# A change to a kernel

A Trainium2 kernel in Tile for eight cores. Each change is traced through the code before it is run; then its result is given, and at the end why.

## The inputs

From the reference program:

~~~python
kernel_name = 'mk_flamingo_gated_d1_seqx_r8_91030b'
~~~

The reference program's inputs, by name, type and shape, before any split over the cores:

~~~text
x: bfloat16 [16, 256, 128]
ctx_512: bfloat16 [16, 1601, 64]
g_xattn: bfloat16 [1]
g_ffn: bfloat16 [1]
L0_xattn_Wk: bfloat16 [128, 128]
L0_xattn_bk: bfloat16 [128]
L0_xattn_Wq: bfloat16 [128, 128]
L0_xattn_bq: bfloat16 [128]
L0_xattn_Wv: bfloat16 [128, 128]
L0_xattn_bv: bfloat16 [128]
L0_xattn_Wck: bfloat16 [64, 128]
L0_xattn_bck: bfloat16 [128]
L0_xattn_Wcq: bfloat16 [128, 128]
L0_xattn_bcq: bfloat16 [128]
L0_xattn_Wcv: bfloat16 [64, 128]
L0_xattn_bcv: bfloat16 [128]
L0_xattn_Wp: bfloat16 [128, 128]
L0_xattn_bp: bfloat16 [128]
L0_ffn_rw1: bfloat16 [128, 512]
L0_ffn_rb1: bfloat16 [512]
L0_ffn_rw2: bfloat16 [512, 8]
L0_ffn_rb2: bfloat16 [8]
L0_ffn_w1: bfloat16 [8, 128, 512]
L0_ffn_b1: bfloat16 [8, 512]
L0_ffn_w2: bfloat16 [8, 512, 128]
L0_ffn_b2: bfloat16 [8, 128]
~~~

## The kernel

This version passes the check below. Parts that the changes do not touch are left out, as marked.

~~~python
import contextlib
from collections import deque
import concourse.bass as bass
import concourse.tile as tile
from concourse import mybir
BF = mybir.dt.bfloat16
F32 = mybir.dt.float32
I32 = mybir.dt.int32
ALU = mybir.AluOpType
ACT = mybir.ActivationFunctionType
AX = mybir.AxisListType
PSUM = bass.MemoryType.PSUM
MESH = ("core_a", "core_b", "hbm")
H, D, C, T = 16, 8, 128, 256
NB = 2
UB = 12
LAG = 2
SC = 1.0 / (8.0 ** 0.5)
SAFE = 70.0
def input_shard_spec():
    return {"x": (MESH, None, None), "ctx_512": (MESH, None, None)}
def kernel(tc, ins, outs):
    nc = tc.nc
    out = outs[0]
    V, S, G, PE, SP = nc.vector, nc.scalar, nc.gpsimd, nc.tensor, nc.sync
    with contextlib.ExitStack() as st:
        cp = st.enter_context(tc.tile_pool(name="const", bufs=1))
        wk = st.enter_context(tc.tile_pool(name="work", bufs=2))
        pp = st.enter_context(tc.tile_pool(name="probs", bufs=8))
        hp = st.enter_context(tc.tile_pool(name="hp", bufs=5))
        pa = st.enter_context(tc.tile_pool(name="pa", bufs=1, space=PSUM))
        banks = {nm: pa.tile([128, 512], F32, name=nm) for nm in ("acc", "bg")}
        slots = {"acc": (3, 144), "bg": (1, 512)}
        ps_stack = contextlib.ExitStack()
        ps = ps_stack.enter_context(tc.tile_pool(name="ps", bufs=2, space=PSUM))
        def sc_tile(name):
            return ps.tile([128, UB, 128], F32, name=name, tag="sc")
        def carve(bank, shape, dt, slot=0):
            w = slots[bank][1]
            lo = slot * w
# ... lines 41 to 51 left out
            return ap
        def bg_tile(shape, dt, name):
            return carve("bg", shape, dt)
        def acc_tile(shape, dt, slot):
            return carve("acc", shape, dt, slot)
        x_sb = cp.tile([128, 4, C], BF, name="x_sb")
        x_v = ins["x"][:].rearrange("b s c -> (b s) c").rearrange("(t p) c -> p t c", p=128)
        ctx = [cp.tile([128, 13, 64], BF, name=f"ctx{b}") for b in range(NB)]
        Wckv = cp.tile([128, 2, 256], BF, name="Wckv")
        def load_ctx(b, eng):
            eng.dma_start(out=ctx[b][:, 0:12, :], in_=ins["ctx_512"][b, 0:1536, :].rearrange("(p k) c -> p k c", k=12))
        def load_ctx_tail(b, eng):
            eng.dma_start(out=ctx[b][0:65, 12, :], in_=ins["ctx_512"][b, 1536:1601, :])
        def load_w(nm, eng, rows=128, cols=128):
            t = cp.tile([rows, cols], BF, name="w_" + nm)
            eng.dma_start(out=t[:], in_=ins[nm][:, :])
            return t
        def load_col(nm, eng):
            t = cp.tile([128, 1], BF, name="c_" + nm)
            eng.dma_start(out=t[:], in_=ins[nm][:].unsqueeze(1))
            return t
        SP.dma_start(out=x_sb[:, 0, :], in_=x_v[:, 0, :])
        load_ctx(0, SP)
        warm = cp.tile([128, 1], F32, name="warm")
# ... lines 76 to 97 left out
        g2 = cp.tile([128, 2], BF, name="g2")
        SP.dma_start(out=g2[:, 0:1], in_=ins["g_xattn"][:].unsqueeze(0).broadcast_to([128, 1]))
        SP.dma_start(out=g2[:, 1:2], in_=ins["g_ffn"][:].unsqueeze(0).broadcast_to([128, 1]))
        bp = cp.tile([1, 128], BF, name="bp")
        SP.dma_start(out=bp[:], in_=ins["L0_xattn_bp"][:].unsqueeze(0))
        rb2 = cp.tile([1, 8], BF, name="rb2")
        SP.dma_start(out=rb2[:], in_=ins["L0_ffn_rb2"][:].unsqueeze(0))
        b2 = cp.tile([8, 128], BF, name="b2")
        SP.dma_start(out=b2[:], in_=ins["L0_ffn_b2"][:, :])
        w1raw = cp.tile([128, 9, 512], BF, name="w1raw")
        w127 = cp.tile([128, 9, 512], BF, name="w127")
# ... lines 109 to 112 left out
        w2 = cp.tile([128, 8, 4, C], BF, name="w2")
        for e in range(8):
            SP.dma_start(out=w2[:, e], in_=ins["L0_ffn_w2"][e].rearrange("(k p) c -> p k c", p=128))
        rw2 = cp.tile([128, 4, 8], BF, name="rw2")
        SP.dma_start(out=rw2[:], in_=ins["L0_ffn_rw2"][:].rearrange("(k p) e -> p k e", p=128))
        hmask = cp.tile([128, H], F32, name="hmask")
        G.memset(hmask[:], 1.0)
        G.affine_select(out=hmask[:], in_=hmask[:], pattern=[[-8, H]], compare_op=ALU.is_ge, fill=0.0, base=0, channel_multiplier=1)
        G.affine_select(out=hmask[:], in_=hmask[:], pattern=[[8, H]], compare_op=ALU.is_ge, fill=0.0, base=7, channel_multiplier=-1)
        hm = cp.tile([128, H, 128], BF, name="hm")
        for h0 in range(0, H, 8):
            S.copy(out=hm[:, h0:h0 + 8, :], in_=hmask[:, h0:h0 + 8].unsqueeze(2).broadcast_to([128, 8, 128]))
        hmb = cp.tile([128, H], BF, name="hmb")
        ident = cp.tile([128, 128], BF, name="ident")
        V.memset(ident[:], 1.0)
        G.affine_select(out=ident[:], in_=ident[:], pattern=[[-1, 128]], compare_op=ALU.is_equal, fill=0.0, base=0, channel_multiplier=1)
        zer = cp.tile([128, 512], BF, name="zer")
        V.memset(zer[:], 0.0)
        ones1 = cp.tile([1, 128], BF, name="ones1")
        G.memset(ones1[:], 1.0)
        twos1 = cp.tile([1, 128], BF, name="twos1")
        G.memset(twos1[:], 2.0)
        v9c_all = cp.tile([128, NB * 12, H, 9], BF, name="v9c")
        v9c = [v9c_all[:, 12 * b:12 * b + 12] for b in range(NB)]
        v9s = cp.tile([128, 4, H, 9], BF, name="v9s")
        v9t = [cp.tile([128, 8, 2, 9], BF, name=f"v9t{b}") for b in range(NB)]
        v9l = [cp.tile([16, H, 9], BF, name=f"v9l{b}") for b in range(NB)]
# ... lines 140 to 147 left out
        yfix = cp.tile([128, 4 * H, 8], BF, name="yfix")
        G.memset(yfix[:], 0.0)
        fixm = cp.tile([128, C], I32, name="fixm")
        G.memset(fixm[:], 0)
        causal = cp.tile([128, 2, 256], F32, name="causal")
        G.memset(causal[:], 0.0)
        for u in range(2):
            G.affine_select(out=causal[:, u, :], in_=causal[:, u, :], pattern=[[-1, 256]], compare_op=ALU.is_ge, fill=-1e30, base=128 * u, channel_multiplier=1)
        def ln_parts(src, dst, n, tagp):
            mv = cp.tile([128, n, 2], F32, name=tagp + "mv")
            var = cp.tile([128, n], F32, name=tagp + "var")
            y = cp.tile([128, n], F32, name=tagp + "y")
            tmp = cp.tile([128, n], F32, name=tagp + "tmp")
            sts = cp.tile([128, n, 6], F32, name=tagp + "st")
            def stats():
                for t in range(n):
                    V.bn_stats(out=sts[:, t, :], in_=src(t))
                for t in range(n):
                    V.bn_aggr(out=mv[:, t, :], in_=sts[:, t, :])
            def guess():
                V.tensor_scalar(out=var[:], in0=mv[:, :, 1], scalar1=1e-5, scalar2=None, op0=ALU.add)
                V.tensor_scalar(out=y[:].bitcast(I32), in0=var[:].bitcast(I32), scalar1=1, scalar2=None, op0=ALU.logical_shift_right)
                V.tensor_scalar(out=y[:].bitcast(I32), in0=y[:].bitcast(I32), scalar1=-1, scalar2=0x5F3759DF, op0=ALU.mult, op1=ALU.add)
            def newton():
                V.tensor_mul(out=tmp[:], in0=y[:], in1=y[:])
                V.scalar_tensor_tensor(out=tmp[:], in0=tmp[:], scalar=-0.5, in1=var[:], op0=ALU.mult, op1=ALU.mult)
                V.scalar_tensor_tensor(out=y[:], in0=tmp[:], scalar=1.5, in1=y[:], op0=ALU.add, op1=ALU.mult)
            def norm():
                for t in range(n):
                    V.tensor_scalar(out=dst(t), in0=src(t), scalar1=mv[:, t, 0:1], scalar2=y[:, t:t + 1], op0=ALU.subtract, op1=ALU.mult)
            return [stats, lambda: [guess(), newton()], newton, norm]
        def layer_norm(src, dst, n, tagp):
            for f in ln_parts(src, dst, n, tagp):
                f()
        xn = cp.tile([128, 4, C], BF, name="xn")
        xT = cp.tile([128, 512], BF, name="xT")
        bias_f = {}
        def fcol(nm, col):
            t = cp.tile([128, 1], F32, name="f_" + nm)
            V.tensor_copy(out=t[:], in_=col[:])
            bias_f[nm] = t
        kT = cp.tile([128, 512], BF, name="kT")
        qT = cp.tile([128, 512], BF, name="qT")
        cqT = cp.tile([128, 512], BF, name="cqT")
        cqbd = [cp.tile([128, H, 128], BF, name=f"cqbd{t}") for t in range(4)]
        qbd = [cp.tile([128, H, 128], BF, name=f"qbd{t}") for t in range(4)]
        def transpose_x(t0, n):
            p = bg_tile([128, n * 128], BF, "ptx")
            for t in range(t0, t0 + n):
                PE.transpose(out=p[:, (t - t0) * 128:(t - t0 + 1) * 128], in_=xn[:, t, :], identity=ident[:])
            V.tensor_copy(out=xT[:, t0 * 128:(t0 + n) * 128], in_=p)
        def proj(W, bias, dst, lo, n):
            p = bg_tile([128, 512], F32, "pproj")
            PE.matmul(p[:, 0:n], W[:], xT[:, lo:lo + n], start=True, stop=True)
            V.tensor_scalar(out=dst[:, lo:lo + n], in0=p[:, 0:n], scalar1=bias_f[bias][:], scalar2=None, op0=ALU.add)
        def blockdiag(dst, src, t, h0, n):
            V.tensor_tensor(out=dst[t][:, h0:h0 + n, :], in0=src[:, t * 128:(t + 1) * 128].unsqueeze(1).broadcast_to([128, n, 128]), in1=hm[:, h0:h0 + n, :], op=ALU.mult)
        def vproj():
            p = bg_tile([128, 4, 128], F32, "pv")
            for t in range(4):
                PE.matmul(p[:, t, :], xT[:, t * 128:(t + 1) * 128], Wv[:], start=True, stop=True)
            V.tensor_copy(out=v9s[:, :, :, 0:8], in_=p.rearrange("p t (h d) -> p t h d", d=8))
        cT_all = cp.tile([128, NB, 7 * 128], BF, name="cT")
        cT = [cT_all[:, b, :].rearrange("p (m f) -> p m f", f=128) for b in range(NB)]
        ckT_all = cp.tile([128, NB, 1601], BF, name="ckT")
        ckT = [ckT_all[:, b, :] for b in range(NB)]
        klbd = [cp.tile([128, H], BF, name=f"klbd{b}") for b in range(NB)]
        Pm = [cp.tile([16, 256], BF, name=f"Pm{b}") for b in range(NB)]
        def copy(eng, out, in_):
            if eng is S:
                S.copy(out=out, in_=in_)
            else:
                eng.tensor_copy(out=out, in_=in_)
        def ctx_tr(b, pt, eng):
            for m in range(6):
                PE.transpose(out=pt[:, m, :], in_=ctx[b][:, 2 * m:2 * m + 2, :].rearrange("p k c -> p (k c)"), identity=ident[:])
            if b:
                PE.transpose(out=pt[0:64, 6, 0:65], in_=ctx[b][0:65, 12, :], identity=ident[0:65, 0:65])
            copy(eng, cT[b][:, 0:6, :], pt[:, 0:6, :])
            if b:
                copy(eng, cT[b][0:64, 6, 0:65], pt[0:64, 6, 0:65])
        def ctx_k(b, lo, hi, p, eng):
            a = lo
            while a < hi:
                hf, m = divmod(a, 6)
                w = min(4, hi - a, 6 - m)
                PE.matmul(p[:, (a - lo) * 128:(a - lo + w) * 128], Wckv[:, hf, 0:128], cT[b][:, m:m + w, :], start=True, stop=True)
                a += w
            o = ckT[b][:, lo * 128:hi * 128]
            if eng is S:
                S.activation(out=o, in_=p[:, 0:(hi - lo) * 128], func=ACT.Identity, bias=bias_f["bck"][:])
            else:
                V.tensor_scalar(out=o, in0=p[:, 0:(hi - lo) * 128], scalar1=bias_f["bck"][:], scalar2=None, op0=ALU.add)
        def ctx_v(b, j0):
            p = bg_tile([128, 4, 128], F32, "pcv")
            for j in range(j0, j0 + 4):
                hf, m = divmod(j, 6)
                PE.matmul(p[:, j - j0, :], cT[b][:, m, :], Wckv[:, hf, 128:256], start=True, stop=True)
            V.tensor_copy(out=v9c[b][:, j0:j0 + 4, :, 0:8], in_=p.rearrange("p j (h d) -> p j h d", d=8))
        def ctx_tr_tail(b):
            pt = bg_tile([128, 128], BF, "ptt")
            PE.transpose(out=pt[0:64, 0:65], in_=ctx[b][0:65, 12, :], identity=ident[0:65, 0:65])
            V.tensor_copy(out=cT[b][0:64, 6, 0:65], in_=pt[0:64, 0:65])
        cls = [cp.tile([64, 16], BF, name=f"cl{b}") for b in range(NB)]
        def ctx_last(b):
            V.tensor_copy(out=cls[b][:], in_=cT[b][0:64, 6, 64:65].broadcast_to([64, 16]))
        def ctx_tail(b):
# ... lines 255 to 265 left out
            klf = wk.tile([128, 1], F32, name="klf", tag="klf")
            V.tensor_copy(out=klf[:], in_=ckT[b][:, 1600:1601])
            V.tensor_scalar(out=klbd[b][:], in0=hmask[:], scalar1=klf[:], scalar2=None, op0=ALU.mult)
        def mini(b):
            p = bg_tile([16, 256], F32, "pmini")
            PE.matmul(p[:], klbd[b][:], cqT[:, b * T:(b + 1) * T], start=True, stop=True)
            S.activation(out=Pm[b][:], in_=p[:], func=ACT.Exp, scale=SC)
        cksq = [cp.tile([128, 1601], BF, name=f"cksq{b}") for b in range(NB)]
        sq = cp.tile([128, 3, 512], BF, name="sq")
        mxs = cp.tile([128, 8, H], BF, name="mxs")
        safe = cp.tile([1, 1], I32, name="safe")
        def square_ctx(b):
            V.tensor_mul(out=cksq[b][:], in0=ckT[b], in1=ckT[b])
        def square_x(*js):
            for i in js:
                src = (kT, cqT, qT)[i]
                V.tensor_mul(out=sq[:, i, :], in0=src[:], in1=src[:])
        def bound_ctx(b):
            p = bg_tile([128, 13, H], F32, "pbc")
            for j in range(13):
                lo = min(j * 128, 1601 - 128)
                PE.matmul(p[:, j, :], cksq[b][:, lo:lo + 128], hmb[:], start=True, stop=True)
            V.tensor_reduce(out=mxs[:, b, :], in_=p.rearrange("p j h -> p h j"), axis=AX.X, op=ALU.max)
        def bound_x():
            p = bg_tile([128, 12, H], F32, "pbx")
            for i in range(3):
                for t in range(4):
                    PE.matmul(p[:, 4 * i + t, :], sq[:, i, t * 128:(t + 1) * 128], hmb[:], start=True, stop=True)
            V.tensor_reduce(out=mxs[:, 2:8, :], in_=p.rearrange("p (g c) h -> p g h c", c=2), axis=AX.X, op=ALU.max)
        col = cp.tile([128, 1], BF, name="col")
        def bound_col():
            p = bg_tile([128, 128], BF, "pbt")
            PE.transpose(out=p, in_=mxs[:].rearrange("p g h -> p (g h)"), identity=ident[:])
            V.tensor_reduce(out=col[:], in_=p, axis=AX.X, op=ALU.max)
        def bound_flag():
            p = bg_tile([1, 128], F32, "pbr")
            PE.matmul(p, col[:], ident[:], start=True, stop=True)
            row = wk.tile([1, 128], F32, name="brow", tag="brow")
            V.tensor_copy(out=row[:], in_=p)
            pr = wk.tile([1, 64], F32, name="bprod", tag="bprod")
            V.tensor_mul(out=pr[:], in0=row[:, 0:64], in1=row[:, 64:128])
            mx = wk.tile([1, 1], F32, name="bmax", tag="bmax")
            V.tensor_reduce(out=mx[:], in_=pr[:], axis=AX.X, op=ALU.max)
            V.tensor_scalar(out=safe[:], in0=mx[:], scalar1=(SAFE / SC) ** 2, scalar2=None, op0=ALU.is_le)
        def true_max_attention():
            V.memset(fixm[:], 1)
            def one(shape, dt, nm):
                return wk.tile(shape, dt, name=nm, tag=nm, bufs=1)
            def flat(ap):
                return ap.rearrange("p a f -> p (a f)")
            with tc.For_i(0, 4 * H, hint_engines=()) as i:
                h, t, b = i % H, i // H, i // (2 * H)
# ... lines 318 to 324 left out
                for kind in ("s", "c"):
                    nk, keys = (13, 1601) if kind == "c" else (2, 256)
                    q = one([128, 128], BF, "qf")
                    V.tensor_mul(out=q[:], in0=(cqT if kind == "c" else qT)[:, bass.ds(t * 128, 128)], in1=flat(hm[:, bass.ds(h, 1), :]))
                    kk = kb if kind == "c" else ks
                    sv = one([128, 1601], F32, "svf")
                    v = one([128, 13, 9], BF, "vf")
                    for lo in range(0, keys, 512):
# ... lines 333 to 335 left out
                        if kind == "s":
                            V.tensor_add(out=sv[:, 0:256], in0=p[:, 0:256], in1=flat(causal[:, bass.ds(t % 2, 1), :]))
                        else:
                            V.tensor_copy(out=sv[:, lo:lo + n], in_=p[:, 0:n])
                    if kind == "s":
                        V.tensor_copy(out=v[:, 0:2, :], in_=v9s[:, bass.ds(b * 2, 2), bass.ds(h, 1), :].rearrange("p j a d -> p j (a d)"))
                    else:
                        p = bg_tile([65, 128], F32, "pf")
                        PE.matmul(p, cb[:], Wckv[0:64, 0, 128:256], start=True, stop=True)
# ... lines 345 to 347 left out
                    m = one([128, 1], F32, "mf")
                    V.tensor_reduce(out=m[:], in_=sv[:, 0:keys], axis=AX.X, op=ALU.max)
                    V.tensor_scalar(out=m[:], in0=m[:], scalar1=-SC, scalar2=None, op0=ALU.mult)
                    P = one([128, 1601], BF, "Pf")
                    S.activation(out=P[:, 0:keys], in_=sv[:, 0:keys], func=ACT.Exp, scale=SC, bias=m[:])
                    PT = one([128, 13, 128], BF, "PTf")
                    for j0 in range(0, nk, 8):
                        p = bg_tile([128, 8, 128], BF, "pf")
                        js = range(j0, min(j0 + 8, nk))
                        for j in js:
                            w = min(128, keys - j * 128)
                            PE.transpose(out=p[0:w, j - j0, :], in_=P[:, j * 128:j * 128 + w], identity=ident[:])
                        full = len([j for j in js if j < 12])
                        V.tensor_copy(out=PT[:, j0:j0 + full, :], in_=p[:, 0:full, :])
                        if js[-1] == 12:
# ... lines 363 to 369 left out
                    y = one([128, 8], F32, "yf" + kind)
                    V.tensor_scalar(out=y[:], in0=o[:, 0:8], scalar1=r[:], scalar2=None, op0=ALU.mult)
                    ys.append(y)
                V.tensor_add(out=flat(yfix[:, bass.ds(i, 1), :]), in0=ys[0][:], in1=ys[1][:])
        tg = cp.tile([128, 2], F32, name="tg")
        def gates():
            S.activation(out=tg[:], in_=g2[:], func=ACT.Tanh)
        w1p = cp.tile([128, 9, 512], BF, name="w1p")
        def prep_w1(e):
            G.tensor_sub(out=w1p[:, e, :], in0=w1raw[:, e, :], in1=w127[:, e, :])
            if e == 8:
                SP.dma_start(out=w1p[127:128, 8, :], in_=ins["L0_ffn_rb1"][:].unsqueeze(0))
            if e == 7:
                SP.dma_start(out=w1p[127:128, 0:8, :], in_=ins["L0_ffn_b1"][:, :].unsqueeze(0))
        crow = cp.tile([1, 128], BF, name="crow")
        bs = cp.tile([128, 1], BF, name="bs")
        def prep_small():
            V.tensor_add(out=bs[:], in0=bv[:], in1=bcv[:])
            V.tensor_scalar(out=htf[:], in0=tg[:, 1:2], scalar1=0.5, scalar2=None, op0=ALU.mult)
        def prep_crow():
            p = bg_tile([1, 128], F32, "pcr")
            PE.matmul(p[:], bs[:], Wp[:], start=True, stop=True)
            V.tensor_add(out=crow[:], in0=p[:], in1=bp[:])
        x2 = cp.tile([128, 4, C], F32, name="x2")
        xn2 = cp.tile([128, 4, C], BF, name="xn2")
        x2T = [cp.tile([128, 128], BF, name=f"x2T{t}") for t in range(4)]
        ysc = {}
        def normalise(t, kind, acc):
            if (t, kind) != (3, "c"):
                raw = wk.tile([128, H, 9], F32, name="raw" + kind, tag="raw" + kind)
                V.tensor_copy(out=raw[:], in_=acc)
                if t < 3:
                    V.memset(acc, 0.0)
                acc = raw[:]
            ysc[t, kind] = acc
        def divide(t, kind):
            acc = ysc[t, kind]
            rec = wk.tile([128, H], F32, name="rec", tag="rec")
            V.reciprocal(out=rec[:], in_=acc[:, :, 8])
            y = wk.tile([128, H, 8], F32, name="y" + kind, tag="y" + kind)
            V.tensor_mul(out=y[:], in0=acc[:, :, 0:8], in1=rec[:].unsqueeze(2).broadcast_to([128, H, 8]))
            ysc[t, kind] = y
        def chain(t):
            st_ = {}
            def a():
                if t < 3:
                    divide(t, "s")
                divide(t, "c")
                y = wk.tile([128, C], BF, name="yb", tag="yb")
                V.tensor_add(out=y[:], in0=ysc[t, "c"][:].rearrange("p h d -> p (h d)"), in1=ysc[t, "s"][:].rearrange("p h d -> p (h d)"))
                V.copy_predicated(out=y[:], mask=fixm[:], data=yfix[:, t * H:(t + 1) * H, :].rearrange("p h d -> p (h d)"))
                st_["y"] = y
            def b():
                pt = bg_tile([128, 128], BF, "pty")
                PE.transpose(out=pt, in_=st_["y"][:], identity=ident[:])
                yT = wk.tile([128, 128], BF, name="yT", tag="yT")
                V.tensor_copy(out=yT[:], in_=pt)
                st_["yT"] = yT
            def c():
                need("crow")
                po = bg_tile([128, 128], F32, "po")
                PE.matmul(po, st_["yT"][:], Wp[:], start=True, stop=False)
                PE.matmul(po, ones1[:], crow[:], start=False, stop=True)
                V.scalar_tensor_tensor(out=x2[:, t, :], in0=po, scalar=tg[:, 0:1], in1=x_sb[:, t, :], op0=ALU.mult, op1=ALU.add)
                lp[0]()
            lp = ln_parts(lambda _: x2[:, t, :], lambda _: xn2[:, t, :], 1, f"ln2{t}")
            def c2():
                lp[1]()
            def c3():
                lp[2]()
                lp[3]()
                V.memset(xn2[:, t, 127:128], 1.0)
            def d():
                p2 = bg_tile([128, 128], BF, "pt2")
                PE.transpose(out=p2, in_=xn2[:, t, :], identity=ident[:])
                V.tensor_copy(out=x2T[t][:], in_=p2)
            return [(a, 0), (b, 1), (c, 1), (c2, 0), (c3, 0), (d, 1)]
        out_sb = cp.tile([128, 4, C], BF, name="out_sb")
        oacc = cp.tile([128, 4, C], F32, name="oacc")
        we = cp.tile([128, 4, 8], F32, name="we")
        htf = cp.tile([128, 1], F32, name="htf")
        def router(t, h, half):
            r = {}
            def a():
                pl = bg_tile([128, 8], F32, "pl")
                for k in range(4):
                    PE.matmul(pl, h()[:, k, :], rw2[:, k, :], start=(k == 0), stop=False)
                PE.matmul(pl, ones1[:] if half == 1.0 else twos1[:], rb2[:], start=False, stop=True)
                lg = wk.tile([128, 8], F32, name="lg", tag="lg")
                V.tensor_copy(out=lg[:], in_=pl)
                mx = wk.tile([128, 8], F32, name="mx", tag="mx")
                V.max(out=mx[:], in_=lg[:])
                dd = wk.tile([128, 1], F32, name="dd", tag="dd")
                V.tensor_sub(out=dd[:], in0=mx[:, 0:1], in1=mx[:, 1:2])
                r.update(lg=lg, mx=mx, dd=dd)
            def b():
                th = wk.tile([128, 1], F32, name="th", tag="th")
                S.activation(out=th[:], in_=r["dd"][:], func=ACT.Tanh, scale=0.5 * half)
                thf = wk.tile([128, 1], F32, name="thf", tag="thf")
                V.tensor_scalar(out=thf[:], in0=th[:], scalar1=tg[:, 1:2], scalar2=None, op0=ALU.mult)
                p2f = wk.tile([128, 1], F32, name="p2f", tag="p2f")
                V.tensor_scalar(out=p2f[:], in0=thf[:], scalar1=-0.5, scalar2=htf[:], op0=ALU.mult, op1=ALU.add)
                wa = wk.tile([128, 8], F32, name="wa", tag="wa")
                wb = wk.tile([128, 8], F32, name="wb", tag="wb")
                V.tensor_scalar(out=wa[:], in0=r["lg"][:], scalar1=r["mx"][:, 1:2], scalar2=p2f[:], op0=ALU.is_ge, op1=ALU.mult)
                V.tensor_scalar(out=wb[:], in0=r["lg"][:], scalar1=r["mx"][:, 0:1], scalar2=thf[:], op0=ALU.is_ge, op1=ALU.mult)
                web = wk.tile([128, 8], BF, name="web", tag="web")
                V.tensor_add(out=web[:], in0=wa[:], in1=wb[:])
                V.tensor_add(out=we[:, t, :], in0=wa[:], in1=wb[:])
                r["web"] = web
            def c():
                pw = bg_tile([8, 128], BF, "pw")
                PE.transpose(out=pw, in_=r["web"][:], identity=ident[:])
                weT = wk.tile([8, 128], BF, name="weT", tag="weT")
                V.tensor_copy(out=weT[:], in_=pw)
                r["weT"] = weT
            def d():
                pq = bg_tile([128, 128], F32, "pq")
                PE.matmul(pq, r["weT"][:], b2[:], start=True, stop=True)
                V.tensor_add(out=oacc[:, t, :], in0=pq, in1=x2[:, t, :] if t < 3 else oacc[:, t, :])
            return [a, b, c, d]
        def router_early(t):
            r = {}
            def hidden():
                p = bg_tile([128, 4, 128], F32, "phe")
                for k in range(4):
                    PE.matmul(p[:, k, :], w1p[:, 8, k * 128:(k + 1) * 128], x2T[t][:], start=True, stop=True)
                r["p"] = p
                mid["v"] = True
            def act():
                r["h"] = hp.tile([128, 4, 128], BF, name="hse", tag="hse", bufs=2)
                th = hp.tile([128, 4, 128], BF, name="tht", tag="tht", bufs=2)
                S.activation(out=th[:], in_=r["p"], func=ACT.Tanh, scale=0.5)
                V.scalar_tensor_tensor(out=r["h"][:], in0=th[:], scalar=1.0, in1=r["p"], op0=ALU.add, op1=ALU.mult)
                mid["v"] = False
            ra, rb, rc, rd = router(t, lambda: r["h"], 0.5)
            return [[(hidden, 1), (act, "pre"), (ra, 1), (rb, "pre"), (rc, 1), (rd, 1)]]
        out_v = out[:].rearrange("b s c -> (b s) c").rearrange("(r t a b) c -> a r t (b c)", r=8, t=4, b=2)
        def gather(t0, n):
            every = cp.tile([64, 8, n, 2 * C], BF, name=f"every{t0}")
            with tc.collective(replica_groups=[list(range(8))], shared_outs=[every[:]], sems=1) as cc:
                (recv,) = cc.sems
                for t in range(n):
                    cc.remote_dma_broadcast_einops(every[:, :, t, :], out_sb[:, t0 + t, :], remote_sem=recv, repeat="R (a b) c -> S a R (b c)", sizes={"a": 64, "b": 2})
                cc.wait_inc(recv, 16 * n, acquire=[every[:]])
            for t in range(n):
                SP.dma_start(out=out_v[:, :, t0 + t, :], in_=every[:, :, t, :])
        bgq = deque()
        cur = deque()
        side = deque()
        done = set()
        clock = {"side": 0}
        mid = {"v": False}
        def add(fn, *args, label=None, w=1):
            bgq.append([(fn, args, label, w)])
        def add_group(fns):
            bgq.append([(f, (), None, w) for f, w in fns])
        def peek():
            if not cur and bgq:
                cur.extend(bgq.popleft())
            return cur[0][3] if cur else None
        def step():
            if peek() is None:
                return 1
            fn, args, label, w = cur.popleft()
            fn(*args)
            if label:
                done.add(label)
            return w
        def pump_pre():
            if peek() == "pre":
                step()
                return True
            return False
        def side_step():
            clock["side"] = 0
            f, w = side.popleft()
            f()
        def pump():
            clock["side"] += 1
            free = "guard" in done and not mid["v"]
            if free and side and side[0][1] and (clock["side"] >= 2 or not (cur or bgq)):
                side_step()
            else:
                for _ in range(2):
                    if peek() == "pre" or step():
                        break
                if free and side and not side[0][1] and not mid["v"]:
                    side_step()
                    return
            if peek() == 0:
                step()
        def flush():
            while cur or bgq or side:
                if side and not mid["v"]:
                    side.popleft()[0]()
                step()
        def need(label):
            while label not in done:
                step()
        def keep_warm(n, src, bank="acc"):
            for _ in range(n):
                PE.matmul(banks[bank][:], zer[:, 0:128], src, start=True, stop=True, skip_group_check=True)
        ms = contextlib.ExitStack()
        ms.enter_context(tc.manual_schedule(engines={mybir.EngineType.PE, mybir.EngineType.Activation, mybir.EngineType.DVE}))
        keep_warm(6, zer[:])
        layer_norm(lambda _: x_sb[:, 0, :], lambda _: xn[:, 0, :], 1, "ln1a")
        pt0 = ps.tile([128, 6, 128], BF, name="pt0", tag="sc")
        for m in range(6):
# ... lines 579 to 584 left out
        pk0 = ps.tile([128, 768], F32, name="pk0", tag="sc")
# ... lines 586 to 589 left out
        PE.matmul(pk0[:, 256:512], Wckv[:, 0, 0:128], cT[0][:, 2:4, :], start=True, stop=True)
        S.activation(out=ckT[0][:, 256:768], in_=pk0[:, 256:768], func=ACT.Identity, bias=bias_f["bck"][:])
        keep_warm(3, cT[0][:, 0:4, :])
        for h0 in range(0, 16, 4):
            blockdiag(cqbd, cqT, 0, h0, 4)
        def bgk():
            return bg_tile([128, 512], F32, "pkh")
        lp = ln_parts(lambda t: x_sb[:, 1 + t, :], lambda t: xn[:, 1 + t, :], 3, "ln1b")
        add(ctx_v, 0, 0, label="cv0_0")
        add(lp[0], w=0)
        add(lambda: ctx_k(0, 6, 10, bgk(), V), label="ck0_6")
        add(lp[1], w=0)
        add(ctx_v, 0, 4, label="cv0_4")
        add(lp[2], w=0)
        add(lambda: ctx_k(0, 10, 12, bgk(), V), label="ck0_10")
        add(lp[3], w=0)
        add(ctx_v, 0, 8, label="cv0_8")
        add(ctx_tr_tail, 0)
        add(ctx_last, 0, w=0)
        add(transpose_x, 1, 3)
        add(ctx_tail, 0)
        add(proj, Wcq, "bcq", cqT, 128, 384, label="tail0")
        add(lambda: [fcol("bq", bq), fcol("bk", bk)], w=0)
        add(proj, Wk, "bk", kT, 0, 512)
        add(proj, Wq, "bq", qT, 0, 512)
        add(vproj)
        add(mini, 0, label="mini0")
        for h0 in range(0, 16, 8):
            add(blockdiag, qbd, qT, 0, h0, 8, label="self0" if h0 else None, w=0)
        for h0 in range(0, 16, 8):
            add(blockdiag, qbd, qT, 1, h0, 8, label="self1" if h0 else None, w=0)
        for h0 in range(0, 16, 8):
            add(blockdiag, cqbd, cqT, 1, h0, 8, label="cross1" if h0 else None, w=0)
        add(square_ctx, 0, w=0)
        add(gates, w="pre")
        add(lambda: ctx_tr(1, bg_tile([128, 7, 128], BF, "ptb"), V))
        add(ctx_last, 1, w=0)
        add(lambda: ctx_k(1, 0, 4, bgk(), V))
        add(square_x, 0, w=0)
        add(lambda: ctx_k(1, 4, 8, bgk(), V))
        add(square_x, 1, 2, w=0)
        add(lambda: ctx_k(1, 8, 12, bgk(), V))
        add(prep_small, w=0)
        add(ctx_tail, 1, label="tail1")
        add(lambda: None)
        add(bound_ctx, 0)
        add(square_ctx, 1, w=0)
# ... lines 637 to 643 left out
        add(prep_crow, label="crow")
        add(mini, 1, label="mini1")
        add(lambda: None, label="flag")
        for t in (2, 3):
            for nm, dst, src in (("self", qbd, qT), ("cross", cqbd, cqT)):
                for h0 in range(0, 16, 8):
                    add(blockdiag, dst, src, t, h0, 8, label=f"{nm}{t}" if h0 else None, w=0)
        done.add("cross0")
        blocks = []
        for t in range(4):
            sl = ([(t, "s0", 0, h) for h in range(H)] if t % 2 else []) + [(t, "sd", 0, h) for h in range(H)]
            cl = [(t, "c", j, h) for j in range(12) for h in range(H)] + [(t, "x", 0, h) for h in range(8)]
            blocks += cl + sl if t == 0 else sl + cl
        left = {}
        for t, kind, j, h in blocks:
            k = (t, "s" if kind[0] == "s" else "c")
            left[k] = left.get(k, 0) + 1
        accs = {}
        def get_acc(t, k):
            if (t, k) not in accs:
                acc = acc_tile([128, H, 9], F32, 0 if k == "c" else (1 if t else 2))
                accs[t, k] = acc
            return accs[t, k]
        def scores(unit):
            s = sc_tile("s")
            i = 0
            while i < len(unit):
                t, kind, j, h = unit[i]
                b = t // 2
                n = 1
                while i + n < len(unit) and (i + n) % 4 and unit[i + n] == (t, kind, j, h + n):
                    n += 1
                if kind == "c":
                    need(f"cross{t}")
                    if b == 0 and j >= 6:
                        need("ck0_6" if j < 10 else "ck0_10")
                    PE.matmul(s[:, i:i + n, :], ckT[b][:, j * 128:j * 128 + 128], cqbd[t][:, h:h + n, :], start=True, stop=True)
                elif kind == "x":
# ... lines 682 to 684 left out
                else:
                    need(f"self{t}")
                    k0 = b * T if kind == "s0" else t * 128
                    PE.matmul(s[:, i:i + n, :], kT[:, k0:k0 + 128], qbd[t][:, h:h + n, :], start=True, stop=True)
                i += n
            return s
        def mask(unit, P):
            i = 0
            while i < len(unit):
                n = 1
                if unit[i][1] == "sd":
                    while i + n < len(unit) and unit[i + n][1] == "sd":
                        n += 1
                    G.affine_select(out=P[:, i:i + n, :], in_=P[:, i:i + n, :], pattern=[[0, n], [1, 128]], compare_op=ALU.is_ge, fill=0.0, base=0, channel_multiplier=-1)
                i += n
        def pvs(unit, P):
            ended = []
            for i, (t, kind, j, h) in enumerate(unit):
                b = t // 2
                k = "s" if kind[0] == "s" else "c"
                acc = get_acc(t, k)
                if kind == "c":
                    if b == 0:
                        need(f"cv0_{j // 4 * 4}")
                    PE.matmul(acc[:, h, :], P[:, i, :], v9c[b][:, j, h, :], start=False, stop=False, skip_group_check=True)
                elif kind == "x":
                    if h == 0:
                        need(f"mini{b}")
                        PE.matmul(acc.rearrange("p h d -> p (h d)"), Pm[b][:, (t % 2) * 128:(t % 2) * 128 + 128], v9l[b][:].rearrange("p h d -> p (h d)"), start=False, stop=False, skip_group_check=True)
                    PE.matmul(acc.rearrange("p (u h) d -> p u h d", u=2)[:, :, h, :], P[:, i, :], v9t[b][:, h], start=False, stop=False, skip_group_check=True)
                else:
                    kt = 2 * b if kind == "s0" else t
                    PE.matmul(acc[:, h, :], P[:, i, :], v9s[:, kt, h, :], start=False, stop=False, skip_group_check=True)
                left[t, k] -= 1
                if left[t, k] == 0:
                    ended.append((t, k, acc))
            for t, k, acc in ended:
                normalise(t, k, acc)
                if left[t, "c"] == 0 and left[t, "s"] == 0 and t < 3:
                    cs = chain(t)
                    side.extend(cs)
                    side.append((lambda t=t: [add_group(g) for g in router_early(t)], 0))
            return bool(ended)
        units = [blocks[i:i + UB] for i in range(0, len(blocks), UB)]
        pend = deque()
        for ui, unit in enumerate(units):
            s = scores(unit)
            if "flag" in done and "guard" not in done:
# ... lines 733 to 735 left out
                done.add("guard")
            n = len(unit)
            P = pp.tile([128, UB, 128], BF, name="P", tag="P")
            pre = pump_pre()
            S.activation(out=P[:, 0:n, :], in_=s[:, 0:n, :], func=ACT.Exp, scale=SC)
            mask(unit, P)
            if 24 <= ui < 33:
                prep_w1((8, 0, 1, 2, 3, 4, 5, 6, 7)[ui - 24])
            pend.append((unit, P))
            masked = any(blk[1] == "sd" for un in units[max(0, ui - 2):ui + 1] for blk in un)
            lag = LAG + 1 if masked else LAG
            if len(pend) > (5 if ui < 8 else lag):
                ended = pvs(*pend.popleft())
                if len(pend) > lag and not ended:
                    pvs(*pend.popleft())
            if not pre:
                pump()
        flush()
        while len(pend) > 1:
            keep_warm(4, zer[:], "bg")
            pvs(*pend.popleft())
        ps_stack.close()
        fh = st.enter_context(tc.tile_pool(name="fh", bufs=2, space=PSUM))
        fo = st.enter_context(tc.tile_pool(name="fo", bufs=2, space=PSUM))
        hid = {}
        pbank = {}
        seq = [(t, e) for t in range(2) for e in range(8)] + [(2, 0), (2, 1), (3, 8)]
        seq += [(2, e) for e in range(2, 8)] + [(3, e) for e in range(8)]
        steps = [f for f, _ in chain(3)]
        r3 = router(3, lambda: hid[3, 8], 1.0)
        at = {0: [steps[0]], 2: [steps[1]], 3: [steps[2]], 4: [steps[3]], 5: [steps[4]], 7: [steps[5]], 11: [r3[0]], 14: [r3[2]], 15: [r3[3]]}
        opair = {"po": None, "held": []}
        def expert_out(t, e):
            if not opair["held"]:
                opair["po"] = fo.tile([128, 2, C], F32, name="poe", tag="poe")
            i = len(opair["held"])
            opair["held"].append((t, e))
            for k in range(4):
                PE.matmul(opair["po"][:, i, :], hid[t, e][:, k, :], w2[:, e, k, :], start=(k == 0), stop=(k == 3))
        def drain_pair():
            for i, (t, e) in enumerate(opair["held"]):
                dst = oacc if e < 7 else out_sb
                V.scalar_tensor_tensor(out=dst[:, t, :], in0=opair["po"][:, i, :], scalar=we[:, t, e:e + 1], in1=(x2 if (t, e) == (3, 0) else oacc)[:, t, :], op0=ALU.mult, op1=ALU.add)
            opair["held"] = []
        outq = deque()
        pairs = [seq[i:i + 2] for i in range(0, len(seq), 2)]
        n = len(pairs)
        for i in range(n + 2):
            if i < n:
                items = pairs[i]
                p = fh.tile([128, 8, 128], F32, name="ph", tag="ph")
                for a, (t, e) in enumerate(items):
                    for k in range(4):
                        PE.matmul(p[:, 4 * a + k, :], w1p[:, e, k * 128:(k + 1) * 128], x2T[t][:], start=True, stop=True)
                h = hp.tile([128, 8, 128], BF, name="hT", tag="hT")
                m = 4 * len(items)
                if i == 0:
                    divide(3, "s")
                    pvs(*pend.popleft())
                if i == 1:
                    keep_warm(2, zer[:], "bg")
                if i == 12:
                    r3[1]()
                S.activation(out=h[:, 0:m, :], in_=p[:, 0:m, :], func=ACT.Silu)
                for a, (t, e) in enumerate(items):
                    hid[t, e] = h[:, 4 * a:4 * a + 4, :]
                outq.append(items)
            for f in at.get(i, []):
                f()
            if i >= 2:
                items = [it for it in outq.popleft() if it[1] < 8]
                for t, e in items:
                    expert_out(t, e)
                drain_pair()
                for t, e in items:
                    if e == 7 and t:
                        gather(*{1: (0, 2), 2: (2, 1), 3: (3, 1)}[t])
        ms.close()
~~~

## The check

Each version is built for the chip and then run in the instruction-level simulator with its race detector on. The run must end, and the outputs must be finite and agree with the reference within bounds. A version can fail by a data race, a semaphore race, a deadlock, NaN or inf, wrong values, a read of memory that it has not written, or a refusal by the build. The simulator fills memory that was never written with NaN and refuses most reads of bytes that still belong to an earlier tile. Tile gives a tile its slot at its first write; tiles of one tag take their slots in the order in which the code first writes them, while other ready work may be reordered; a deadlock over slots is found when the kernel is built.

## Change 1, to the kernel above

~~~diff
--- before.py
+++ after.py
@@ -159,26 +159,26 @@
             y = cp.tile([128, n], F32, name=tagp + "y")
             tmp = cp.tile([128, n], F32, name=tagp + "tmp")
             sts = cp.tile([128, n, 6], F32, name=tagp + "st")
-            def stats():
-                for t in range(n):
-                    V.bn_stats(out=sts[:, t, :], in_=src(t))
-                for t in range(n):
-                    V.bn_aggr(out=mv[:, t, :], in_=sts[:, t, :])
-            def guess():
-                V.tensor_scalar(out=var[:], in0=mv[:, :, 1], scalar1=1e-5, scalar2=None, op0=ALU.add)
-                V.tensor_scalar(out=y[:].bitcast(I32), in0=var[:].bitcast(I32), scalar1=1, scalar2=None, op0=ALU.logical_shift_right)
-                V.tensor_scalar(out=y[:].bitcast(I32), in0=y[:].bitcast(I32), scalar1=-1, scalar2=0x5F3759DF, op0=ALU.mult, op1=ALU.add)
-            def newton():
-                V.tensor_mul(out=tmp[:], in0=y[:], in1=y[:])
-                V.scalar_tensor_tensor(out=tmp[:], in0=tmp[:], scalar=-0.5, in1=var[:], op0=ALU.mult, op1=ALU.mult)
-                V.scalar_tensor_tensor(out=y[:], in0=tmp[:], scalar=1.5, in1=y[:], op0=ALU.add, op1=ALU.mult)
-            def norm():
-                for t in range(n):
-                    V.tensor_scalar(out=dst(t), in0=src(t), scalar1=mv[:, t, 0:1], scalar2=y[:, t:t + 1], op0=ALU.subtract, op1=ALU.mult)
-            return [stats, lambda: [guess(), newton()], newton, norm]
+            stats = [lambda t=t: V.bn_stats(out=sts[:, t, :], in_=src(t)) for t in range(n)]
+            stats += [lambda t=t: V.bn_aggr(out=mv[:, t, :], in_=sts[:, t, :]) for t in range(n)]
+            guess = [
+                lambda: V.tensor_scalar(out=var[:], in0=mv[:, :, 1], scalar1=1e-5, scalar2=None, op0=ALU.add),
+                lambda: V.tensor_scalar(out=y[:].bitcast(I32), in0=var[:].bitcast(I32), scalar1=1, scalar2=None, op0=ALU.logical_shift_right),
+                lambda: V.tensor_scalar(out=y[:].bitcast(I32), in0=y[:].bitcast(I32), scalar1=-1, scalar2=0x5F3759DF, op0=ALU.mult, op1=ALU.add),
+            ]
+            newton = [
+                lambda: V.tensor_mul(out=tmp[:], in0=y[:], in1=y[:]),
+                lambda: V.scalar_tensor_tensor(out=tmp[:], in0=tmp[:], scalar=-0.5, in1=var[:], op0=ALU.mult, op1=ALU.mult),
+                lambda: V.scalar_tensor_tensor(out=y[:], in0=tmp[:], scalar=1.5, in1=y[:], op0=ALU.add, op1=ALU.mult),
+            ]
+            norm = [lambda t=t: V.tensor_scalar(out=dst(t), in0=src(t), scalar1=mv[:, t, 0:1], scalar2=y[:, t:t + 1], op0=ALU.subtract, op1=ALU.mult) for t in range(n)]
+            return [stats, guess + newton, newton, norm]
+        def run(ops):
+            for f in ops:
+                f()
         def layer_norm(src, dst, n, tagp):
-            for f in ln_parts(src, dst, n, tagp):
-                f()
+            for ops in ln_parts(src, dst, n, tagp):
+                run(ops)
         xn = cp.tile([128, 4, C], BF, name="xn")
         xT = cp.tile([128, 512], BF, name="xT")
         bias_f = {}
@@ -390,6 +390,7 @@
             p = bg_tile([1, 128], F32, "pcr")
             PE.matmul(p[:], bs[:], Wp[:], start=True, stop=True)
             V.tensor_add(out=crow[:], in0=p[:], in1=bp[:])
+        dveq = deque()
         x2 = cp.tile([128, 4, C], F32, name="x2")
         xn2 = cp.tile([128, 4, C], BF, name="xn2")
         x2T = [cp.tile([128, 128], BF, name=f"x2T{t}") for t in range(4)]
@@ -425,19 +426,22 @@
                 yT = wk.tile([128, 128], BF, name="yT", tag="yT")
                 V.tensor_copy(out=yT[:], in_=pt)
                 st_["yT"] = yT
-            def c():
+            def c(late=False):
                 need("crow")
                 po = bg_tile([128, 128], F32, "po")
                 PE.matmul(po, st_["yT"][:], Wp[:], start=True, stop=False)
                 PE.matmul(po, ones1[:], crow[:], start=False, stop=True)
                 V.scalar_tensor_tensor(out=x2[:, t, :], in0=po, scalar=tg[:, 0:1], in1=x_sb[:, t, :], op0=ALU.mult, op1=ALU.add)
-                lp[0]()
+                if late:
+                    dveq.extend(lp[0] + lp[1] + lp[2] + lp[3])
+                    dveq.append(lambda: V.memset(xn2[:, t, 127:128], 1.0))
+                else:
+                    run(lp[0])
             lp = ln_parts(lambda _: x2[:, t, :], lambda _: xn2[:, t, :], 1, f"ln2{t}")
             def c2():
-                lp[1]()
+                run(lp[1])
             def c3():
-                lp[2]()
-                lp[3]()
+                run(lp[2] + lp[3])
                 V.memset(xn2[:, t, 127:128], 1.0)
             def d():
                 p2 = bg_tile([128, 128], BF, "pt2")
@@ -448,35 +452,40 @@
         oacc = cp.tile([128, 4, C], F32, name="oacc")
         we = cp.tile([128, 4, 8], F32, name="we")
         htf = cp.tile([128, 1], F32, name="htf")
-        def router(t, h, half):
+        def router(t, h, half, late=False):
             r = {}
+            def defer(ops):
+                if late:
+                    dveq.extend(ops)
+                else:
+                    run(ops)
+            def small(nm, w=1, dt=F32):
+                return wk.tile([128, w], dt, name=nm, tag=nm)
             def a():
                 pl = bg_tile([128, 8], F32, "pl")
                 for k in range(4):
                     PE.matmul(pl, h()[:, k, :], rw2[:, k, :], start=(k == 0), stop=False)
                 PE.matmul(pl, ones1[:] if half == 1.0 else twos1[:], rb2[:], start=False, stop=True)
-                lg = wk.tile([128, 8], F32, name="lg", tag="lg")
-                V.tensor_copy(out=lg[:], in_=pl)
-                mx = wk.tile([128, 8], F32, name="mx", tag="mx")
-                V.max(out=mx[:], in_=lg[:])
-                dd = wk.tile([128, 1], F32, name="dd", tag="dd")
-                V.tensor_sub(out=dd[:], in0=mx[:, 0:1], in1=mx[:, 1:2])
+                lg, mx, dd = small("lg", 8), small("mx", 8), small("dd")
                 r.update(lg=lg, mx=mx, dd=dd)
+                defer([
+                    lambda: V.tensor_copy(out=lg[:], in_=pl),
+                    lambda: V.max(out=mx[:], in_=lg[:]),
+                    lambda: V.tensor_sub(out=dd[:], in0=mx[:, 0:1], in1=mx[:, 1:2]),
+                ])
             def b():
-                th = wk.tile([128, 1], F32, name="th", tag="th")
+                th, thf, p2f = small("th"), small("thf"), small("p2f")
+                wa, wb, web = small("wa", 8), small("wb", 8), small("web", 8, BF)
                 S.activation(out=th[:], in_=r["dd"][:], func=ACT.Tanh, scale=0.5 * half)
-                thf = wk.tile([128, 1], F32, name="thf", tag="thf")
-                V.tensor_scalar(out=thf[:], in0=th[:], scalar1=tg[:, 1:2], scalar2=None, op0=ALU.mult)
-                p2f = wk.tile([128, 1], F32, name="p2f", tag="p2f")
-                V.tensor_scalar(out=p2f[:], in0=thf[:], scalar1=-0.5, scalar2=htf[:], op0=ALU.mult, op1=ALU.add)
-                wa = wk.tile([128, 8], F32, name="wa", tag="wa")
-                wb = wk.tile([128, 8], F32, name="wb", tag="wb")
-                V.tensor_scalar(out=wa[:], in0=r["lg"][:], scalar1=r["mx"][:, 1:2], scalar2=p2f[:], op0=ALU.is_ge, op1=ALU.mult)
-                V.tensor_scalar(out=wb[:], in0=r["lg"][:], scalar1=r["mx"][:, 0:1], scalar2=thf[:], op0=ALU.is_ge, op1=ALU.mult)
-                web = wk.tile([128, 8], BF, name="web", tag="web")
-                V.tensor_add(out=web[:], in0=wa[:], in1=wb[:])
-                V.tensor_add(out=we[:, t, :], in0=wa[:], in1=wb[:])
                 r["web"] = web
+                defer([
+                    lambda: V.tensor_scalar(out=thf[:], in0=th[:], scalar1=tg[:, 1:2], scalar2=None, op0=ALU.mult),
+                    lambda: V.tensor_scalar(out=p2f[:], in0=thf[:], scalar1=-0.5, scalar2=htf[:], op0=ALU.mult, op1=ALU.add),
+                    lambda: V.tensor_scalar(out=wb[:], in0=r["lg"][:], scalar1=r["mx"][:, 0:1], scalar2=thf[:], op0=ALU.is_ge, op1=ALU.mult),
+                    lambda: V.tensor_scalar(out=wa[:], in0=r["lg"][:], scalar1=r["mx"][:, 1:2], scalar2=p2f[:], op0=ALU.is_ge, op1=ALU.mult),
+                    lambda: V.tensor_add(out=we[:, t, :], in0=wa[:], in1=wb[:]),
+                    lambda: V.tensor_add(out=web[:], in0=wa[:], in1=wb[:]),
+                ])
             def c():
                 pw = bg_tile([8, 128], BF, "pw")
                 PE.transpose(out=pw, in_=r["web"][:], identity=ident[:])
@@ -596,13 +605,13 @@
             return bg_tile([128, 512], F32, "pkh")
         lp = ln_parts(lambda t: x_sb[:, 1 + t, :], lambda t: xn[:, 1 + t, :], 3, "ln1b")
         add(ctx_v, 0, 0, label="cv0_0")
-        add(lp[0], w=0)
+        add(run, lp[0], w=0)
         add(lambda: ctx_k(0, 6, 10, bgk(), V), label="ck0_6")
-        add(lp[1], w=0)
+        add(run, lp[1], w=0)
         add(ctx_v, 0, 4, label="cv0_4")
-        add(lp[2], w=0)
+        add(run, lp[2], w=0)
         add(lambda: ctx_k(0, 10, 12, bgk(), V), label="ck0_10")
-        add(lp[3], w=0)
+        add(run, lp[3], w=0)
         add(ctx_v, 0, 8, label="cv0_8")
         add(ctx_tr_tail, 0)
         add(ctx_last, 0, w=0)
@@ -762,8 +771,8 @@
         seq = [(t, e) for t in range(2) for e in range(8)] + [(2, 0), (2, 1), (3, 8)]
         seq += [(2, e) for e in range(2, 8)] + [(3, e) for e in range(8)]
         steps = [f for f, _ in chain(3)]
-        r3 = router(3, lambda: hid[3, 8], 1.0)
-        at = {0: [steps[0]], 2: [steps[1]], 3: [steps[2]], 4: [steps[3]], 5: [steps[4]], 7: [steps[5]], 11: [r3[0]], 14: [r3[2]], 15: [r3[3]]}
+        r3 = router(3, lambda: hid[3, 8], 1.0, late=True)
+        at = {0: [steps[0]], 2: [steps[1]], 3: [lambda: steps[2](late=True)], 8: [steps[5]], 11: [r3[0]], 14: [r3[2]], 15: [r3[3]]}
         opair = {"po": None, "held": []}
         def expert_out(t, e):
             if not opair["held"]:
@@ -772,10 +781,14 @@
             opair["held"].append((t, e))
             for k in range(4):
                 PE.matmul(opair["po"][:, i, :], hid[t, e][:, k, :], w2[:, e, k, :], start=(k == 0), stop=(k == 3))
+        def small_op():
+            if dveq:
+                dveq.popleft()()
         def drain_pair():
             for i, (t, e) in enumerate(opair["held"]):
                 dst = oacc if e < 7 else out_sb
                 V.scalar_tensor_tensor(out=dst[:, t, :], in0=opair["po"][:, i, :], scalar=we[:, t, e:e + 1], in1=(x2 if (t, e) == (3, 0) else oacc)[:, t, :], op0=ALU.mult, op1=ALU.add)
+                small_op()
             opair["held"] = []
         outq = deque()
         pairs = [seq[i:i + 2] for i in range(0, len(seq), 2)]
@@ -807,6 +820,7 @@
                 for t, e in items:
                     expert_out(t, e)
                 drain_pair()
+                small_op()
                 for t, e in items:
                     if e == 7 and t:
                         gather(*{1: (0, 2), 2: (2, 1), 3: (3, 1)}[t])
~~~

### Trace

1. Inventory, in diff order.
- `ln_parts`: the functions become lists of one-op lambdas over the same `mv`, `var`, `y`, `tmp`, `sts`. `run` is added, and `layer_norm` uses it.
- `dveq = deque()` is new.
- `chain.c`: gains `late`. When it is true, the four norm lists and the `xn2` memset go to `dveq`.
- `c2`, `c3`: wrapped in `run`.
- `router`: gains `late`, `defer` and `small`. Work tags `lg`, `mx`, `dd`, `th`, `thf`, `p2f`, `wa`, `wb`, `web` keep their shapes. `wb` now comes before `wa`, and `we` before `web`.
- `add(lp[k])` becomes `add(run, lp[k])`.
- `r3` is late. In `at`, steps 3 and 4 are dropped and step 5 moves from trip 7 to trip 8.
- `small_op` pops one entry, once per drained expert and once after `drain_pair()`.

2. Are the rewritten norms the same arithmetic in the eager case? `stats` binds `t=t`, and so does `norm`. `guess + newton` makes a new list, then `newton` again, then `norm`: the old order. `layer_norm` runs each list. `add(run, lp[0], w=0)` passes the list as the single argument in `args`, and `fn(*args)` unpacks it. For t < 3, `side_step` calls `f()` with `late=False`, so `run(lp[0])` executes. The eager path is unchanged.

3. Eager router: `defer` runs the ops at once. `dd` is written in `a` before `b` reads it. `wa` and `wb` are independent and both precede the adds. `r["web"]` is set before the write, but `c` is called later. Creating tiles early is harmless, since a slot is given at first write and each tag has one tile per call. Nothing changes for t < 3.

4. The final loop needs its pairs. `seq` has 16 + 3 + 6 + 8 = 33 items, so `n` = 17 pairs and trips 0 to 18.
- Pairs 0 to 7: t = 0 and 1.
- Pair 8: (2,0),(2,1). Pair 9: (3,8),(2,2). Pair 10: (2,3),(2,4). Pair 11: (2,5),(2,6).
- Pair 12: (2,7),(3,0). Pair 13: (3,1),(3,2). Pair 14: (3,3),(3,4). Pair 15: (3,5),(3,6). Pair 16: (3,7).

Trip i appends pair i and, from i = 2, pops pair i − 2. A trip that drains two experts therefore pops three queue entries.

5. Is the late layer norm finished before `steps[5]` at trip 8? At trip 3, `steps[2](late=True)` queues 2 + 6 + 3 + 1 + 1 = 13 entries. The `at` functions come before the drain in the trip, so trip 3 already pops three. The totals are 3, 6, 9 and 12 after trips 3 to 6, and 13 during trip 7. At trip 8 the transpose of `xn2[:, 3, :]` finds the norm and the memset issued. Pair 9 at trip 9 first reads `x2T[3]`, which is written at trip 8. This place holds.

6. Does the interleaving disturb `po` or `x2`? The `scalar_tensor_tensor` that reads `po` stays immediate in `c`. `x2[:, 3, :]` is therefore written at trip 3, and only `sts`, `mv`, `var`, `y`, `tmp` and `xn2` are touched later, in queue order. The queued ops are traced in the order of popping, and Tile derives their dependencies from that order.

7. Is `pl` still intact when its copy is popped? At trip 11, `r3[0]` issues the matmuls into the `bg` bank and queues `[copy, max, sub]`. The queue was empty after step 5. The copy is the first entry popped in that same trip, and no other `bg` user lies between: `expert_out` writes the `fo` pool. `hid[3, 8]` exists since trip 9. No clash here. The unseen lines of `carve` do not affect this order.

8. Is `dd` written before `r3[1]` at trip 12? Trip 11 pops pair 9, `[(3, 8), (2, 2)]`. The filter `if it[1] < 8` leaves only `(2, 2)`. `drain_pair` has one held expert, so `small_op()` runs once there and once after it: two pops, `V.tensor_copy(out=lg[:], in_=pl)` and `V.max(out=mx[:], in_=lg[:])`. `V.tensor_sub(out=dd[:], ...)` stays queued.

9. Following that to trip 12: `if i == 12: r3[1]()` stands before the Silu activation and before the trip's drain. `b` immediately issues `S.activation(out=th[:], in_=r["dd"][:], func=ACT.Tanh, scale=0.5 * half)`. At this point no instruction has been emitted that writes this `dd` tile. It is a fresh tile from `small("dd")`; the earlier `dd` tiles belong to t = 0, 1, 2. Tile tracks dependencies in traced order, so no read-after-write edge can exist. The later sub could at most be made to wait for this read. The read hits a tile that nothing has written, in a slot it does not yet own or one last holding an earlier token tile's `dd`.

10. Does the shortfall carry on? `b` queues six ops behind the sub, seven in all. Trip 12 drains pair 10 and pops `sub, thf, p2f`. Trip 13 drains pair 11 and pops `wb, wa, we`. At trip 14, `r3[2]` runs before the drain and transposes `r["web"][:]`, while the `web` add is still the last entry. That is a second read of an unwritten tile, from the same one-entry shortfall.

11. Other consumers: `we[:, 3, :]` is popped in trip 13 and first used in trip 14 for (3,0), so its order is right, though its values derive from the bad `th`. `oacc[:, 3, :]` is written by (3,0) in trip 14 before `r3[3]` reads it in trip 15. The tail gathers keep their places. `small_op` guards an empty queue, so no exception arises. New operands keep their former engines and memories.

12. Weighing: the premature read of `dd` is certain, fixed by Python's emission order and not by timing. It comes before the `web` read. Wrong values would need the stale bytes to be accepted, but for this read of `dd` the check refuses unwritten memory and another tile's bytes. A slot deadlock is conceivable, since the slot comes with a write that follows the read, but the plainer form is a read of a tile never written. The forecast is a failure on the read of `dd` at trip 12.

Verdict before the run: it reads memory that it has not written, or goes out of bounds (chance of passing: 3 in 100).

### Result

The version read memory that it had not written, or went out of bounds.

~~~text
concourse.bass_interp.WorkerFailure: Worker process crashed during simulation: 1 (exit code 1), 2 (exit code 1), 3 (exit code 1), 4 (exit code 1), 5 (exit code 1), 6 (exit code 1), 7 (exit code 1), 8 (exit code 1)
Worker 1 raised RuntimeError: Attempt to read data for sbuf tensor dd_2544 (id: 302) accessed memory that's potentially conflicting with
- dd_1786 (line 463, id: 225)
(The other workers' errors are in this exception's `raised`, and on stderr.)
~~~

## Trying a fix

Steps 8 and 9 found this fault, and step 10 its repeat on `web`. The message's `dd_2544` is the unwritten tile that trip 12 reads; `dd_1786`, id 225, is an earlier tile with the same tag. Single-expert trips must also pop three entries.

~~~diff
--- before.py
+++ after.py
@@ -821,5 +821,6 @@
                     expert_out(t, e)
                 drain_pair()
-                small_op()
+                for _ in range(3 - len(items)):
+                    small_op()
                 for t, e in items:
                     if e == 7 and t:
~~~

Trip 11 now pops copy, max and sub before `r3[1]`. Trips 12 and 13 pop all six later entries, so `web` is written before the transpose in trip 14. Trips with two experts keep their three pops, and the 13 norm entries still end in trip 7. No tile, tag or bank is added. What remains is a fault hidden behind the first, likely only in lines left out, so passing is favoured. Chance of passing: 93 in 100.

The patched version passed the check.

The pass confirms that `dd` is now written before `r3[1]` reads it, and the count of pops shows the same for `web` and `r3[2]`; the patched version was not run on a chip. The patch cures the fault and keeps the queue. "Single-expert trips must also pop three" holds for trip 11; trip 18, with `(3, 7)`, finds the queue empty. One `small_op()` just before `r3[1]()` would also mend the order.

## Why change 1 failed

The deciding rule is Tile's, not one of the chip: Tile tracks dependencies in traced order, so a write emitted later cannot feed an earlier read. Before the change, `V.tensor_sub` was emitted inside `a`, ahead of `b`.

A chip would be harmed by the same program order: `th` would come from stale bytes, and the router weights of t = 3 with it (not run).

The trace in hindsight. Steps 8 and 9 decided it, and both hold. Step 9 left open what the slot held; the message settles it as bytes of an older `dd` tile. That also settles step 12's doubt about a slot deadlock: the program was built and simulated. Step 10's second fault was not reached in the failing run, and the patched version lacks it: trip 12 pops thf, p2f, wb and trip 13 pops wa, we, web. Step 7 left `carve` unseen, and nothing turned on it.

To carry over. When eager instructions are moved to a queue that a loop drains, count the pops in every trip between the enqueue and the first consumer that is still emitted directly, and include the trip whose filter removes an item.
